# A change to a kernel

A Trainium2 kernel in raw Bass. Each change is traced through the code before it is run; then its result is given, and at the end why.

## The inputs

From the reference program:

~~~python
kernel_name = 'mk_adaln_d1_jaxref_r4_297c4b'
~~~

The reference program's inputs, by name, type and shape:

~~~text
L0_attn_hidden_states: float32 [2, 2048, 256]
L0_attn_ln_gamma: float32 [256]
L0_attn_ln_beta: float32 [256]
L0_attn_W_qkv: float32 [768, 256]
L0_attn_b_qkv: float32 [768]
L0_attn_W_out: float32 [256, 256]
L0_attn_b_out: float32 [256]
L0_ffn_gate_w: float32 [8, 256]
L0_ffn_gate_b: float32 [8]
L0_ffn_w1: float32 [8, 256, 256]
L0_ffn_b1: float32 [8, 256]
L0_ffn_w2: float32 [8, 256, 256]
L0_ffn_b2: float32 [8, 256]
L0_ffn_w3: float32 [8, 256, 256]
L0_ffn_b3: float32 [8, 256]
L0_c: float32 [2, 256]
L0_wmod: float32 [256, 1536]
~~~

## The kernel

This version passes the check below. Parts that the changes do not touch are left out, as marked.

~~~python
import concourse.bass as bass
from concourse import mybir
from contextlib import ExitStack
P = 128
B, S, H = 2, 2048, 256
HEADS, HD = 16, 16
EXPERTS = 8
EPS = 1e-5
FLOOR = 0.25
KC = H // P
CHUNK = 512
CHUNKS = S // CHUNK
TILES = CHUNK // P
STILES = S // P
HEADROWS = B * HEADS
# ... lines 16 to 20 left out
C_COND, C_BQK, C_LNG, C_LNB = 0, 4, 8, 10
# ... lines 22 to 24 left out
R_BV, R_BO, R_GB = 0, H, 2 * H
NROWS = 2 * H + EXPERTS
SA, CA, GA, SB_, CB, GB = range(6)
M_CA, M_SA, M_GA, M_GB = range(4)
def build(nc, x, cols, rows, wmod, wqkv_t, wout_t, gate_t, w1, w2, w3, b3, ident, ident_b, out):
    f32, f32r, bf16, u32 = mybir.dt.float32, mybir.dt.float32r, mybir.dt.bfloat16, mybir.dt.uint32
    ALU, ACT, AX = mybir.AluOpType, mybir.ActivationFunctionType, mybir.AxisListType
    ds = bass.ds
# ... lines 33 to 35 left out
    def sem(name):
        return ctx.enter_context(nc.semaphore(name))
    with ctx:
        q_parts = nc.dram_tensor("q_parts", [PARTS, HEADROWS * HD, S], bf16, kind="Internal").ap()
        k_parts = nc.dram_tensor("k_parts", [PARTS, HEADROWS * HD, S], bf16, kind="Internal").ap()
        xs = sb("xs", [P, B, STILES, H])
        cs = sb("cs", [P, NCOLS])
        rs = sb("rs", [P, NROWS])
        mod = sb("mod", [P, B, 4, H])
        gah = sb("gah", [P, B, 2, H])
        mean1 = sb("mean1", [P, B, STILES])
        rstd1 = sb("rstd1", [P, B, STILES])
        modc = sb("modc", [P, 2, KC, B])
        wout = sb("wout", [P, KC, H])
        gatew = sb("gatew", [P, KC, EXPERTS])
        b3s = sb("b3s", [EXPERTS, H])
        idf = sb("idf", [P, P])
        idb = sb("idb", [P, P], bf16)
        cw = sb("cw", [P, B, STILES, EXPERTS])
        small = sb("small", [P, 384])
        raw = sb("raw", [P, 3, KC, H])
        exb = sb("exb", [P, 2, 2 * KC])
        t3 = sb("t3", [P, 4 * TILES * H])
        at = [0]
# ... lines 60 to 70 stand in the diff
        mneg = piece(4)
        mres = piece(4)
        mres2 = piece(4)
        sig = piece(4)
        free_at_first = piece(3)
        ctx_sum = [piece(TILES * (HD + 1)).rearrange("p (t n) -> p t n", t=TILES) for _ in range(2)]
        rec = [piece(4) for _ in range(B)]
        logits = sb("logits", [P, B, STILES, EXPERTS])
        mparts = [sb(f"mparts{n}", [P, PARTS, TILES], bf16) for n in range(2)]
        mrows = [sb(f"mrows{n}", [PARTS * TILES, P], bf16) for n in range(2)]
        b3g = sb("b3g", [EXPERTS, B, H])
        early = ExitStack()
        def sb_early(name, shape, dt=f32):
            return early.enter_context(nc.sbuf_tensor(name, shape, dt))
        vall = sb_early("vall", [P, HEADROWS * STILES * HD])
        pall = sb_early("pall", [P, STILES * CHUNK])
        q6 = sb_early("q6", [P, 2, S], bf16)
        k6 = sb_early("k6", [P, 2, S], bf16)
# ... lines 89 to 94 stand in the diff
            return late.enter_context(nc.sbuf_tensor(name, shape, dt))
        ht_h = sb_late("ht_h", [P, KC, B, S], f32r)
        ht_l = sb_late("ht_l", [P, KC, B, S], f32r)
        wx_h = sb_late("wx_h", [P, 2, 4, KC, H], f32r)
        wx_l = sb_late("wx_l", [P, 2, 4, KC, H], f32r)
        with nc.sbuf_tensor("call", [P, HEADROWS * STILES * HD], f32) as call:
            pass
        hid_h = sb_late("hid_h", [P, 2, B, KC, CHUNK], f32r)
        hid_l = sb_late("hid_l", [P, 2, B, KC, CHUNK], f32r)
# ... lines 104 to 108 left out
        h_tile = s1[:, 0].rearrange("p b (t f) -> p b t f", f=H)
        y_tile = s1[:, 1].rearrange("p b (t f) -> p b t f", f=H)
        xn_t = s1[:, 2].rearrange("p b (k s) -> p b k s", k=KC)
        wm = call[:, 4096:4096 + KC * 6 * H].rearrange("p (k n) -> p k n", k=KC)
        qk_f = pall[:, 0:4 * CHUNK].rearrange("p (o s) -> p o s", o=4)
        parts = pall[:, 4 * CHUNK:].bitcast(bf16).rearrange("p (b o r s) -> p b o r s", b=B, o=4, r=PARTS)
        rest = acc_sb
        prob = pall[:, :].rearrange("p (k s) -> p k s", s=CHUNK)
        t3v = t3[:, :].rearrange("p (u n) -> p u n", u=4)
        k6f = k6[:, :, :].bitcast(f32)
        wqkv = t3[:, 2 * TILES * H:2 * TILES * H + KC * 3 * H].rearrange("p (k n) -> p k n", k=KC)
        c_tile = [k6f[:, b].rearrange("p (t f) -> p t f", f=H) for b in range(B)]
        z_tile = [t3v[:, b].rearrange("p (t f) -> p t f", f=H) for b in range(B)]
        hc_t = ctx_t = [t3v[:, 2 + b].rearrange("p (k s) -> p k s", k=KC) for b in range(B)]
        cwt = [t3v[0:EXPERTS, 2 + n, 0:CHUNK] for n in range(2)]
        h_full = t3v[:, 0].rearrange("p (n s) -> p n s", n=2)
        cond_b = t3v[:, 0, 0:KC * B * P].rearrange("p (k b n) -> p k b n", k=KC, b=B)
        gtmp = t3v[:, 1, 0:2 * H].rearrange("p (a n) -> p a n", a=2)
# ... lines 127 to 133 stand in the diff
        BACK = [4, 2, 4] + [3] * 12 + [2]
        SCORE, ST = 0, 3
        acc_ps = ps[:, ACC, :]
        ctx_ps = ps[:, MISC, :].rearrange("p (t g n) -> p t g n", t=TILES, g=4)
        mt_ps = ps[0:PARTS * TILES, MISC, 0:P // 2].bitcast(bf16)
        cols_in = sem("cols_in")
        const_in = sem("const_in")
        x_in = [sem(f"x_in{n}") for n in range(2)]
# ... lines 142 to 147 left out
        dve_step = sem("dve_step")
        pool_step = sem("pool_step")
        var_ready = sem("var_ready")
        std_ready = sem("std_ready")
# ... lines 152 to 154 left out
        xr_done = sem("xr_done")
# ... lines 156 to 185 left out
        proj_mm = sem("proj_mm")
        proj_read = sem("proj_read")
        z_ready = sem("z_ready")
        ht_mm = sem("ht_mm")
        ht_ready = sem("ht_ready")
        gate_mm = sem("gate_mm")
        gl_read = sem("gl_read")
        logits_less = sem("logits_less")
        gate_exp = sem("gate_exp")
        cw_done = sem("cw_done")
        cwt_mm = sem("cwt_mm")
# ... lines 197 to 202 stand in the diff
        w_split = sem("w_split")
        h_mm = sem("h_mm")
        relu_out = sem("relu_out")
        low_out = sem("low_out")
        l3_mm = sem("l3_mm")
        l3_out = sem("l3_out")
        o_out = [sem(f"o_out{b}") for b in range(B)]
        CONSTS = 7 * 16
        STEPS = HEADROWS * CHUNKS
# ... lines 212 to 214 left out
        def wait_apart(eng, semaphore, value):
            eng.wait_ge(semaphore, value)
            eng.nop(nofuse=True)
        def on_two(ap, n):
            return ap.unsqueeze(1).to_broadcast([P, n, ap.shape[1]])
        block = ctx.enter_context(nc.Block())
        @block.sync
        def _(sp):
            sp.dma_start(cs[:, :], cols).then_inc(cols_in, 16)
            xv = x.rearrange("b (t p) f -> p b t f", p=P)
            for c in range(CHUNKS):
                for b in range(B):
                    t = ds(c * TILES, TILES)
                    sp.dma_start(xs[:, b, t, :], xv[:, b, t, :]).then_inc(x_in[c > 0], 16)
                if c == 0:
# ... lines 230 to 232 left out
                    sp.dma_start(wout[:, :, :], wout_t.rearrange("(k p) n -> p k n", p=P)).then_inc(const_in, 16)
# ... lines 234 to 237 left out
            with sp.Fori(0, CHUNKS) as c:
                for b in range(B):
                    sp.wait_ge(parts_ready, c * (4 * B) + 4 * (b + 1))
                    for o in range(4):
                        row = (b * KC + o % KC) * P
                        dst = (q_parts, k_parts)[o // KC][:, row:row + P, ds(c * CHUNK, CHUNK)]
                        sp.dma_start(dst.rearrange("r p s -> p r s"), parts[:, b, o]).then_inc(parts_out[b], 16)
            def load_head(g, s):
                for term, (qr, kr) in enumerate(((0, 0), (0, 1), (0, 2), (1, 0), (1, 1), (2, 0))):
                    for dst, src, r in ((q6, q_parts, qr), (k6, k_parts, kr)):
                        sp.dma_start(dst[term * HD:(term + 1) * HD, s, :],
                                     src[r, ds(g * HD, HD), :]).then_inc(head_in[s], 16)
            def load_m(n, par, s, c):
                sp.wait_ge(mt_copied, n + 1)
                for r in range(PARTS):
                    sp.dma_start(q6[TROWS + r:TROWS + r + 1, s, c * CHUNK:(c + 1) * CHUNK],
# ... lines 254 to 270 left out
            with sp.Fori(1, HEADROWS // 2 - 1) as i:
                steps(i, False, False)
            steps(HEADROWS // 2 - 1, False, True)
# ... lines 274 to 277 left out
            with sp.Fori(1, EXPERTS) as e:
# ... lines 279 to 281 left out
            for c in range(CHUNKS):
                for b in range(B):
                    sp.wait_ge(l3_out, 4 * (FLAT - CHUNKS + c + 1) + 2 * (b + 1))
                    t = ds(c * TILES, TILES)
                    sp.dma_start(ov[:, b, t, :], xs[:, b, t, :]).then_inc(o_out[b], 16)
# ... lines 287 to 289 left out
        def _(pe):
# ... lines 291 to 293 left out
            for b in range(B):
                for n in range(3):
                    for k in range(KC):
                        last = mm(ps[:, 3 * b + n, :], cond_b[:, k, b, :], wm[:, k, n * CHUNK:(n + 1) * CHUNK],
                                  start=(k == 0), stop=(k == KC - 1))
            for kind, blk in enumerate((SB_, CB)):
                for f in range(KC):
                    for k in range(KC):
                        col = (kind * KC + f) * B
                        last = mm(ps[:, 6, col:col + B], wm[:, k, blk * H + f * P:blk * H + (f + 1) * P],
# ... lines 304 to 307 left out
            def project(c, first):
                for b in range(B):
# ... lines 310 to 312 left out
                    for k in range(KC):
                        for t in range(TILES):
                            last = nc.tensor.transpose(ps[:, k, t * P:(t + 1) * P],
                                                       y_tile[:, b, t, k * P:(k + 1) * P], idf[:, :])
                    last.then_inc(xt_mm, 1)
                for b in range(B):
                    pe.wait_ge(xn_ready, c * (2 * B) + 2 * (b + 1))
                    for o in range(4):
                        if not (first and b == 0):
                            pe.wait_ge(part1_ready, c * (4 * B) + (4 * b + o - 3))
                        for k in range(KC):
                            last = mm(ps[:, 2 + o, :], wqkv[:, k, o * P:(o + 1) * P], xn_t[:, b, k, :],
                                      start=(k == 0), stop=(k == KC - 1))
                        last.then_inc(qk_mm, 1)
                    for u in range(2):
                        if not (first and b == 0):
                            pe.wait_ge(v_ready, c * (2 * B) + (2 * b + u - 1))
                        for t in (2 * u, 2 * u + 1):
                            for k in range(KC):
                                last = mm(ps[:, 6 + u, (t % 2) * H:(t % 2 + 1) * H],
                                          xn_t[:, b, k, t * P:(t + 1) * P], wqkv[:, k, 2 * H:3 * H],
# ... lines 334 to 336 left out
            with pe.Fori(1, CHUNKS) as c:
                project(c, False)
            def scores(n, s, c, u):
# ... lines 340 to 342 left out
                q0 = c * CHUNK + t * P
                mm(ps[:, SCORE + RING[u], :], q6[0:TROWS, s, q0:q0 + P],
                   k6[0:TROWS, s, kb * CHUNK:(kb + 1) * CHUNK], start=True, stop=True).then_inc(scores_mm, 1)
# ... lines 346 to 349 left out
            def pv(n, s, q):
# ... lines 351 to 353 left out
                for j in range(4):
                    k = 4 * q + j
                    last = mm(ps[32 * j:32 * (j + 1), ACC, :], vs[:, s, k, :], prob[:, k, :],
                              start=(q == 0), stop=(q == QUADS - 1))
                last.then_inc(pv_mm, 1)
            def ctx_out(n, par):
                pe.wait_ge(acc_out, n + 1)
                for t in range(TILES):
                    last = nc.tensor.transpose(ps[:, MISC, t * P:(t + 1) * P], acc_sb[:, par, t * P:(t + 1) * P],
                                               idf[:, :])
                last.then_inc(ctx_mm, 1)
            def steps(i, first, last):
                for s in range(2):
                    for c in range(CHUNKS):
# ... lines 368 to 376 left out
                        for q in range(QUADS):
                            for j in range(4):
# ... lines 379 to 381 left out
                                mm(ps[:, ST + RING[k], :], k6[0:TROWS + PARTS, s, k * P:(k + 1) * P],
                                   q6[0:TROWS + PARTS, s, c * CHUNK:(c + 1) * CHUNK],
# ... lines 384 to 411 left out
            with pe.Fori(1, HEADROWS // 2 - 1) as i:
                steps(i, False, False)
            steps(HEADROWS // 2 - 1, False, True)
# ... lines 415 to 417 left out
            def front(c, first):
                for b in range(B):
# ... lines 420 to 424 left out
                    for k in range(KC):
                        for t in range(TILES):
                            last = nc.tensor.transpose(ps[:, k, t * P:(t + 1) * P],
                                                       c_tile[b][:, t, k * P:(k + 1) * P], idf[:, :])
                    last.then_inc(ct_mm, 1)
                for b in range(B):
                    pe.wait_ge(ct_ready, c * (2 * B) + 2 * (b + 1))
                    if not first:
                        pe.wait_ge(proj_read, c * B + (b - 1))
# ... lines 434 to 440 stand in the diff
                for b in range(B):
                    pe.wait_ge(z_ready, c * B + (b + 1))
                    if not (first and b == 0):
                        pe.wait_ge(ht_ready, c * (2 * B) + 2 * b)
                    for k in range(KC):
                        for t in range(TILES):
                            last = nc.tensor.transpose(ps[:, 6 + k, t * P:(t + 1) * P],
                                                       z_tile[b][:, t, k * P:(k + 1) * P], idf[:, :])
                    last.then_inc(ht_mm, 1)
                for b in range(B):
                    pe.wait_ge(ht_ready, c * (2 * B) + 2 * (b + 1))
                    for t in range(TILES):
                        for k in range(KC):
                            last = mm(ps[:, b, t * EXPERTS:(t + 1) * EXPERTS],
# ... lines 455 to 460 stand in the diff
            with pe.Fori(1, CHUNKS - 1) as c:
# ... lines 462 to 482 stand in the diff
                for k in range(KC):
                    for a, m in ((0, 0), (1, 0), (0, 1)):
                        last = mm(o, stationary[a](k), moving[m](k), start=(n == 0), stop=(n == 3 * KC - 1))
                        n += 1
                return last
            pe.wait_ge(ht_low, B * KC * CHUNKS)
            with pe.Fori(0, EXPERTS // 2) as e2:
                for s in range(2):
                    wait_apart(pe, w_split, e2 * 2 + (s + 1))
                    with pe.Fori(0, CHUNKS) as c:
                        f = e2 * (2 * CHUNKS) + c + s * CHUNKS
                        for b in range(B):
                            for fo in range(KC):
                                pe.wait_ge(relu_out, f * 8 + (2 * b + fo + 1))
                                three(ps[:, 2 * b + fo, :],
                                      [lambda k, w=w: w[:, s, 0, k, fo * P:(fo + 1) * P] for w in (wx_h, wx_l)],
                                      [lambda k, h=h: h[:, k, b, ds(c * CHUNK, CHUNK)] for h in (ht_h, ht_l)]
                                      ).then_inc(h_mm, 1)
                        for b in range(B):
                            pe.wait_ge(low_out, f * 8 + (2 * b + 4))
                            for fo in range(KC):
                                three(ps[:, 2 * b + fo, :],
                                      [lambda k, w=w: w[:, s, 1, k, fo * P:(fo + 1) * P] for w in (wx_h, wx_l)],
                                      [lambda k, h=h: h[:, 0, b, k, :] for h in (hid_h, hid_l)]).then_inc(h_mm, 1)
                        for b in range(B):
                            pe.wait_ge(low_out, f * 8 + (4 + 2 * b + 4))
                            for u in range(2):
                                pe.wait_ge(l3_out, f * 4 + (2 * b + u + 1))
                                for t in (2 * u, 2 * u + 1):
                                    last = three(ps[:, 4 + 2 * b + u, (t % 2) * H:(t % 2 + 1) * H],
# ... lines 513 to 517 left out
        def _(act):
            act.wait_ge(cols_in, 16)
            nc.scalar.activation(sig, cs[:, C_COND:C_COND + 4], ACT.Exp, scale=-1.0).then_inc(sig_done, 1)
            act.wait_ge(const_in, CONSTS)
            def root(nth, b):
                act.wait_ge(var_ready, nth + 1)
                nc.scalar.activation(std[b], var[b], ACT.Sqrt).then_inc(std_ready, 1)
            def transposed(c, b):
                act.wait_ge(xt_mm, c * B + (b + 1))
                for k in range(KC):
                    nc.scalar.activation(xn_t[:, b, k, :], ps[:, k, :], ACT.Identity,
                                         scale=cs[:, C_LNG + k:C_LNG + k + 1],
                                         bias=cs[:, C_LNB + k:C_LNB + k + 1]).then_inc(xn_ready, 1)
            def projected(c, b, first):
                if not first:
                    act.wait_ge(parts_out[b], c * (16 * 4))
                for o in range(4):
# ... lines 535 to 537 left out
                    bias = cs[:, C_BQK + o:C_BQK + o + 1]
                    nc.scalar.activation(qk_f[:, o, :], ps[:, 2 + o, :], ACT.Identity, bias=bias)
                    nc.scalar.activation(parts[:, b, o, 0, :], ps[:, 2 + o, :], ACT.Identity,
                                         bias=bias).then_inc(part1_ready, 1)
            def pair(c, first, last):
                nth = c * (2 * B) + 2 * B
                transposed(c, 0)
                transposed(c, 1)
                for b in range(B):
                    if not last:
                        root(nth + b, b)
                for b in range(B):
                    projected(c, b, first)
                    if not last:
                        root(nth + (B + b), b)
# ... lines 553 to 555 left out
            with act.Fori(1, CHUNKS - 1) as c:
                pair(c, False, False)
            pair(CHUNKS - 1, False, True)
            def acc_copy(n, par):
                act.wait_ge(pv_mm, (n + 1) * QUADS)
                nc.scalar.activation(acc_sb[:, par, :], acc_ps, ACT.Copy).then_inc(acc_out, 1)
            def m_copy(n, par, fresh, in_place):
# ... lines 563 to 565 left out
                nc.scalar.activation(mrows[par][:, :], mt_ps, ACT.Copy).then_inc(mt_copied, 1)
            def steps(i, first, last):
                for s in range(2):
                    for c in range(CHUNKS):
                        n = i * (2 * CHUNKS) + (s * CHUNKS + c)
                        step0 = first and s == 0 and c == 0
                        for k in range(STILES):
# ... lines 573 to 575 left out
                            nc.scalar.activation(prob[:, k, :], ps[:, ST + RING[k], :], ACT.Exp,
                                                 scale=HD ** -0.5).then_inc(exp_done, 1)
# ... lines 578 to 589 left out
            with act.Fori(1, HEADROWS // 2 - 1) as i:
                steps(i, False, False)
            steps(HEADROWS // 2 - 1, False, True)
# ... lines 593 to 595 left out
            def front(c):
                for b in range(B):
                    if not (isinstance(c, int) and c == 0):
                        wait_apart(act, ct_mm, (c - 1) * B + (b + 1))
                    nc.scalar.activation(c_tile[b].rearrange("p t (h d) -> p h t d", d=HD),
                                         ctx_h[:, b, :, ds(c * TILES, TILES), :], ACT.Copy).then_inc(c_copied, 1)
                for b in range(B):
                    act.wait_ge(ct_mm, c * B + (b + 1))
                    if not (isinstance(c, int) and c < 2):
                        act.wait_ge(gate_mm, (c - 2) * B + (b + 1))
                        act.wait_ge(ht_low, (c - 2) * (B * KC) + KC * (b + 1))
# ... lines 607 to 632 stand in the diff
                    act.wait_ge(b3_mm, m - 1)
                nc.scalar.activation(cwt[m % 2], ps[0:EXPERTS, 6 + m % 2, :], ACT.Copy).then_inc(cwt_ready, 1)
            act.wait_ge(acc_init, B * CHUNKS)
            with act.Fori(0, EXPERTS // 2) as e2:
                for s in range(2):
                    with act.Fori(0, CHUNKS) as c:
                        f = e2 * (2 * CHUNKS) + c + s * CHUNKS
                        for j in range(8):
                            l, b, fo = j // 4, j // 2 % 2, j % 2
                            bank, bias = ps[:, 2 * b + fo, :], exb[:, s, KC * l + fo:KC * l + fo + 1]
                            act.wait_ge(h_mm, f * 8 + (j + 1))
                            nc.scalar.activation(hid_h[:, l, b, fo, :], bank, ACT.Relu, bias=bias)
                            act.wait_ge(low_out, f * 8 + (j + 1))
                            nc.scalar.activation(h_full[:, j % 2, :], bank, ACT.Relu,
                                                 bias=bias).then_inc(relu_out, 1)
        @block.vector
        def _(dve):
            v = nc.vector
            count = [0]
            def step(ins):
                ins.then_inc(dve_step, 1)
                count[0] += 1
                dve.wait_ge(dve_step, count[0])
            v.memset(vs[:, :, :, :], 0.0).then_inc(dve_step, 1)
            v.memset(k6[96:128, :, :], 1.0)
            dve.wait_ge(dve_step, 1)
            count[0] = 1
            v.memset(vs[:, :, :, HD:HD + 1], 1.0).then_inc(fixed_done, 1)
            dve.wait_ge(cols_in, 16)
            dve.wait_ge(sig_done, 1)
            step(v.tensor_scalar(mneg, sig, 1.0, None, ALU.add))
            step(v.reciprocal(mres, mneg))
            step(v.tensor_tensor(silu, mres, cs[:, C_COND:C_COND + 4], ALU.mult))
            for k in range(KC):
                v.tensor_copy(cond_b[:, k], silu[:, k * B:(k + 1) * B].unsqueeze(2).to_broadcast([P, B, P])
# ... lines 668 to 693 stand in the diff
                return xs[:, b, ds(t, 1), :].rearrange("p t f -> p (t f)")
            def first_norm(c, b, at):
                normalise(lambda t: x_tile(b, c * TILES + t), b, at, c * (2 * B) + b)
                v.tensor_copy(mean1[:, b, ds(c * TILES, TILES)], mv[b][:, :, 0])
                v.tensor_copy(rstd1[:, b, ds(c * TILES, TILES)], rstd[b])
                for t in range(TILES):
                    last = centred(h_tile[:, b, t, :], x_tile(b, c * TILES + t), b, t)
                last.then_inc(ln1_done, 1)
            def second_norm(c, b, at):
                wait_apart(dve, h_ready, c * B + (b + 1))
                normalise(lambda t: h_tile[:, b, t, :], b, at, c * (2 * B) + (B + b))
                for t in range(TILES):
                    last = centred(y_tile[:, b, t, :], h_tile[:, b, t, :], b, t)
                last.then_inc(y_ready, 1)
            def split(c, b, at):
                for o in range(4):
                    dve.wait_ge(rest_ready, c * (4 * B) + (4 * b + o + 1))
                    v.tensor_copy(parts[:, b, o, 1, :], rest[:, o % 2, :]).then_inc(dve_step, 1)
                    dve.wait_ge(dve_step, at + o + 1)
                    v.tensor_tensor(parts[:, b, o, 2, :], rest[:, o % 2, :], parts[:, b, o, 1, :],
                                    ALU.subtract).then_inc(parts_ready, 1)
                for u in range(2):
                    dve.wait_ge(v_mm, c * (2 * B) + (2 * b + u + 1))
                    v.tensor_tensor(
                        v_heads[:, b * HEADS:(b + 1) * HEADS, ds(c * TILES + 2 * u, 2), :].rearrange(
                            "p h t d -> p t h d"),
                        ps[:, 6 + u, :].rearrange("p (t h d) -> p t h d", t=2, d=HD),
                        on_two(rs[:, R_BV:R_BV + H], 2).rearrange("p t (h d) -> p t h d", d=HD),
                        ALU.add).then_inc(v_ready, 1)
            NORMS, SPLITS = 2 * B * LN, B * 4
            def pair(c, at, last):
                if not last:
                    for b in range(B):
                        first_norm(c + 1, b, at + b * LN)
                at += 0 if last else B * LN
                for b in range(B):
                    split(c, b, at)
                    at += 4
                    if not last:
                        second_norm(c + 1, b, at)
                        at += LN
            dve.wait_ge(x_in[0], 16 * B)
            base = count[0]
            for b in range(B):
                first_norm(0, b, base + b * LN)
            count[0] = base + B * LN
            dve.wait_ge(mod_mm, 1)
            dve.wait_ge(const_in, CONSTS)
            for b in range(B):
                def blk(i):
                    return ps[:, 3 * b + i // 2, (i % 2) * H:(i % 2 + 1) * H]
                v.tensor_scalar(mod[:, b, M_CA], blk(CA), 1.0, None, ALU.add)
                v.tensor_copy(mod[:, b, M_SA], blk(SA))
                for m, i in ((M_GA, GA), (M_GB, GB)):
                    v.tensor_scalar(gtmp[:, 0], blk(i), 0.0, 2.0, ALU.is_ge, ALU.mult)
                    step(v.tensor_scalar(gtmp[:, 1], blk(i), -1.0, FLOOR, ALU.mult, ALU.max))
                    step(v.tensor_tensor(gtmp[:, 1], blk(i), gtmp[:, 1], ALU.max))
                    step(v.scalar_tensor_tensor(mod[:, b, m], gtmp[:, 0], -1.0, gtmp[:, 1], ALU.add, ALU.mult))
                v.tensor_tensor(gah[:, b, 0], mod[:, b, M_GA], mod[:, b, M_CA], ALU.mult)
                step(v.tensor_tensor(gtmp[:, 0], mod[:, b, M_SA], rs[:, R_BO:R_BO + H], ALU.add))
                step(v.tensor_tensor(gah[:, b, 1], gtmp[:, 0], mod[:, b, M_GA], ALU.mult))
                v.tensor_tensor(b3g[:, b], b3s[:, :], mod[0:EXPERTS, b, M_GB], ALU.mult)
            cview = ps[:, 6, 0:2 * KC * B].rearrange("p (m k b) -> p m k b", m=2, k=KC)
            v.tensor_copy(modc[:, 0], cview[:, 0])
            v.tensor_scalar(modc[:, 1], cview[:, 1], 1.0, None, ALU.add).then_inc(mod_done, 1)
            dve.wait_ge(mod_done, 1)
            dve.wait_ge(x_in[1], 16 * B * (CHUNKS - 1))
            base = count[0]
            for b in range(B):
                second_norm(0, b, base + b * LN)
            base += B * LN
            with dve.Fori(0, CHUNKS - 1) as c:
                pair(c, c * (NORMS + SPLITS) + base, False)
            base += (NORMS + SPLITS) * (CHUNKS - 1)
            pair(CHUNKS - 1, base, True)
            base += SPLITS
            def maximum(n, par, o):
# ... lines 771 to 773 left out
                v.tensor_reduce(mx[par][:, o // 4, o % 4:o % 4 + 1], ps[:, SCORE + RING[o], :],
# ... lines 775 to 780 left out
            def context_sum(n, par):
# ... lines 782 to 784 left out
                v.tensor_reduce(ctx_sum[par], ctx_ps[:, :, :, 0:HD + 1].rearrange("p t g n -> p t n g"),
                                AX.X, ALU.add).then_inc(ctx_read, 1)
            def context_rec(n, par):
                dve.wait_ge(ctx_read, n + 1)
                v.reciprocal(rec[par], ctx_sum[par][:, :, HD]).then_inc(rec_ready, 1)
# ... lines 790 to 805 left out
                    maximum(n, n, o)
                if n == 0:
                    top(0, 0, True)
            steps(0, True, False)
            with dve.Fori(1, HEADROWS // 2 - 1) as i:
                steps(i, False, False)
            steps(HEADROWS // 2 - 1, False, True)
# ... lines 813 to 850 stand in the diff
            def over(a):
                return a.unsqueeze(2).to_broadcast(wide)
            iota = on_two(cs[:, C_IOTA:C_IOTA + EXPERTS], NT)
            left, where, one, two = gate_t5
            top, at_top, total, inv = gate_s
            dve.wait_ge(gl_read, B * CHUNKS)
            step(v.tensor_reduce(top, gate_p, AX.X, ALU.max))
            v.tensor_tensor(gate_p, gate_p, over(top), ALU.subtract).then_inc(logits_less, 1)
            dve.wait_ge(gate_exp, 1)
            step(v.tensor_reduce(total, gate_p, AX.X, ALU.add))
            step(v.reciprocal(inv, total))
            step(v.tensor_tensor(left, gate_p, over(inv), ALU.mult))
            step(v.tensor_copy(gate_p, left))
            for chosen in (one, two):
                step(v.tensor_reduce(top, left, AX.X, ALU.max))
                step(v.tensor_tensor(where, left, over(top), ALU.is_lt))
                step(v.scalar_tensor_tensor(where, where, float(EXPERTS), iota, ALU.mult, ALU.add))
                step(v.tensor_reduce(at_top, where, AX.X, ALU.min))
                step(v.tensor_tensor(chosen, iota, over(at_top), ALU.is_equal))
                if chosen is one:
                    step(v.scalar_tensor_tensor(left, one, -2.0, left, ALU.mult, ALU.add))
            v.tensor_tensor(one, one, gate_p[:, :, 0:1].to_broadcast(wide), ALU.mult)
            step(v.tensor_tensor(two, two, gate_p[:, :, 1:2].to_broadcast(wide), ALU.mult))
            v.tensor_tensor(cw[:, :, :, :].rearrange("p b t e -> p (b t) e"), one, two,
                            ALU.add).then_inc(cw_done, 1)
            for m in range(B * CHUNKS):
                b, c = m // CHUNKS, m % CHUNKS
                dve.wait_ge(b3_mm, m + 1)
                for u in range(2):
                    xt = xs[:, b, c * TILES + 2 * u:c * TILES + 2 * u + 2, :]
                    last = v.tensor_tensor(xt, xt, ps[:, 2 + 2 * (m % 2) + u, :].rearrange(
                        "p (t f) -> p t f", f=H), ALU.add)
                last.then_inc(acc_init, 1)
            dve.wait_ge(acc_init, B * CHUNKS)
# ... lines 885 to 887 left out
            with dve.Fori(0, EXPERTS // 2) as e2:
                for s in range(2):
                    with dve.Fori(0, CHUNKS) as c:
                        f = e2 * (2 * CHUNKS) + c + s * CHUNKS
                        for j in range(8):
                            l, b, fo = j // 4, j // 2 % 2, j % 2
                            dve.wait_ge(relu_out, f * 8 + (4 + j + 1))
                            v.tensor_tensor(hid_l[:, l, b, fo, :], h_full[:, j % 2, :],
                                            hid_h[:, l, b, fo, :].bitcast(f32), ALU.subtract).then_inc(low_out, 1)
                        for b in range(B):
                            for u in range(2):
                                dve.wait_ge(l3_mm, f * 4 + (2 * b + u + 1))
                                for t in (2 * u, 2 * u + 1):
                                    tile = xs[:, b, ds(c * TILES + t, 1), :].rearrange("p t f -> p (t f)")
                                    w = cw[:, b, ds(c * TILES + t, 1), ds(e2 * 2 + s, 1)].rearrange(
                                        "p t e -> p (t e)")
                                    last = v.scalar_tensor_tensor(
                                        tile, ps[:, 4 + 2 * b + u, (t % 2) * H:(t % 2 + 1) * H], w, tile,
                                        ALU.mult, ALU.add)
                                last.then_inc(l3_out, 1)
        @block.gpsimd
        def _(pool):
            g = nc.gpsimd
            pool.wait_ge(mod_done, 1)
            def modulate(c, b, at):
                h = h_tile[:, b]
                pool.wait_ge(ln1_done, c * B + (b + 1))
                g.tensor_tensor(h, h, on_two(mod[:, b, M_CA], TILES), ALU.mult).then_inc(pool_step, 1)
                pool.wait_ge(pool_step, at + 1)
                g.tensor_tensor(h, h, on_two(mod[:, b, M_SA], TILES), ALU.add).then_inc(h_ready, 1)
            def leave(c, b, first):
                for o in range(4):
# ... lines 920 to 922 left out
                    g.tensor_tensor(rest[:, o % 2, :], qk_f[:, o, :], parts[:, b, o, 0, :],
                                    ALU.subtract).then_inc(rest_ready, 1)
# ... lines 925 to 932 left out
            with pool.Fori(1, CHUNKS - 1) as c:
                pair(c, False, False)
            pair(CHUNKS - 1, False, True)
            base = B * CHUNKS
            def stage_v(gi, s):
                g.tensor_copy(vs[:, s, :, 0:HD], v_heads[:, ds(gi, 1), :, :].rearrange(
                    "p g t d -> p (g t) d")).then_inc(v_staged, 1)
            def residual(i):
                for b in range(B):
                    x_t = xs[:, b, ds(i * 1, 1), :].rearrange("p t f -> p (t f)")
                    r = xr[:, b]
                    wide = [P, H]
                    chain = ((r, x_t, mean1[:, b, ds(i * 1, 1)].to_broadcast(wide), ALU.subtract),
                             (r, r, rstd1[:, b, ds(i * 1, 1)].to_broadcast(wide), ALU.mult),
                             (r, r, gah[:, b, 0], ALU.mult), (r, r, gah[:, b, 1], ALU.add))
# ... lines 948 to 950 left out
                    ins = g.tensor_tensor(x_t, x_t, r, ALU.add)
                ins.then_inc(xr_done, 1)
            STEP = 5
            def m_prepare(n, par, fresh):
                at = n * STEP + base
# ... lines 956 to 959 left out
                g.tensor_scalar(mneg, mtop[par], -1.0, None, ALU.mult).then_inc(pool_step, 1)
                wait_apart(pool, pool_step, at + 1)
                g.tensor_copy(pa[:, 0, :], mneg).then_inc(pool_step, 1)
                pool.wait_ge(pool_step, at + 2)
                g.tensor_tensor(mres, mneg, pa[:, 0, :], ALU.subtract).then_inc(pool_step, 1)
                wait_apart(pool, pool_step, at + 3)
                g.tensor_copy(pa[:, 1, :], mres).then_inc(pool_step, 1)
                pool.wait_ge(pool_step, at + 4)
                g.tensor_tensor(mres2, mres, pa[:, 1, :], ALU.subtract).then_inc(pool_step, 1)
                wait_apart(pool, pool_step, at + 5)
                g.tensor_copy(pa[:, 2, :], mres2).then_inc(m_parts, 1)
            def context(n, par):
                wait_apart(pool, rec_ready, n + 1)
                g.tensor_tensor(ctx_q[:, ds(n * TILES, TILES), :], ctx_sum[par][:, :, 0:HD],
                                rec[par].unsqueeze(2).to_broadcast([P, TILES, HD]),
                                ALU.mult).then_inc(ctx_done, 1)
# ... lines 976 to 983 left out
                        if not (last and s == 1 and c == CHUNKS - 1):
                            m_prepare(n + 1, (c + 1) % 2, first and s == 0 and c == 0)
                        if not (first and s == 0 and c < 2):
                            context(n - 2, c % 2)
                        if s == 0 and c == 2:
                            residual(i)
            pool.wait_ge(v_ready, 2 * B * CHUNKS)
# ... lines 991 to 1002 stand in the diff
                wait_apart(pool, raw_in, (e + 1) * (3 * 16))
                g.tensor_copy(exb[:, s, :], cs[:, ds(C_EB + e * (2 * KC), 2 * KC)])
                n = 0
                for slot in range(2):
                    g.tensor_copy(wx_h[:, s, slot], raw[:, slot]).then_inc(w_step, 1)
                    wait_apart(pool, w_step, at + (n + 1))
                    g.tensor_tensor(wx_l[:, s, slot], raw[:, slot], wx_h[:, s, slot].bitcast(f32),
                                    ALU.subtract).then_inc(w_step, 1)
                    n += 2
                for b in range(B):
                    pool.wait_ge(w_step, at + n)
                    g.tensor_tensor(w3g, raw[:, 2], on_two(mod[:, b, M_GB], KC), ALU.mult).then_inc(w_step, 1)
                    wait_apart(pool, w_step, at + (n + 1))
                    g.tensor_copy(wx_h[:, s, 2 + b], w3g).then_inc(w_step, 1)
                    pool.wait_ge(w_step, at + (n + 2))
                    g.tensor_tensor(wx_l[:, s, 2 + b], w3g, wx_h[:, s, 2 + b].bitcast(f32),
                                    ALU.subtract).then_inc(w_split if b else w_step, 1)
# ... lines 1020 to 1028 stand in the diff
def kernel(**inputs):
    import ml_dtypes
    import numpy as np
    from concourse import bacc
    from concourse.bass_utils import run_bass_kernel_spmd
    a = {n.replace("L0_", ""): np.asarray(v) for n, v in inputs.items()}
    def columns(v):
        return v.reshape(-1, KC, P).transpose(2, 0, 1).reshape(P, -1)
# ... lines 1037 to 1039 left out
    cols = np.concatenate([cond, columns(a["attn_b_qkv"][:2 * H]), columns(a["attn_ln_gamma"]),
                           columns(a["attn_ln_beta"]), columns(np.stack([a["ffn_b1"], a["ffn_b2"]], axis=1)),
                           repeated(np.arange(EXPERTS, dtype=np.float32))], axis=1)
    rows = np.concatenate([repeated(a["attn_b_qkv"][2 * H:]), repeated(a["attn_b_out"]),
# ... lines 1044 to 1055 left out
    out = nc.dram_tensor("out", (B, S, H), mybir.dt.float32, kind="ExternalOutput").ap()
    build(nc, out=out, **aps)
    return run_bass_kernel_spmd(nc, [arrays], core_ids=[0]).results[0]["out"]
~~~

## The check

Each version is built for the chip and then run in the instruction-level simulator with its race detector on. The run must end, and the outputs must be finite and agree with the reference within bounds. A version can fail by a data race, a semaphore race, a deadlock, NaN or inf, wrong values, a read of memory that it has not written, or a refusal by the build. The simulator fills memory that was never written with NaN and refuses most reads of bytes that still belong to an earlier tile.

## Change 1, to the kernel above

~~~diff
--- before.py
+++ after.py
@@ -60,11 +60,11 @@
         def piece(n):
             at[0] += n
             return small[:, at[0] - n:at[0]]
-        stats = [piece(TILES * 6).rearrange("p (t n) -> p t n", n=6) for _ in range(B)]
-        mv = [piece(TILES * 2).rearrange("p (t n) -> p t n", n=2) for _ in range(B)]
-        rstd = [piece(TILES) for _ in range(B)]
-        var = [piece(TILES) for _ in range(B)]
-        std = [piece(TILES) for _ in range(B)]
+        stats2 = piece(B * TILES * 6).rearrange("p (t n) -> p t n", n=6)
+        mv2 = piece(B * TILES * 2).rearrange("p (t n) -> p t n", n=2)
+        rstd2, var2, std2 = (piece(B * TILES) for _ in range(3))
+        stats, mv, rstd, var, std = ([a[:, b * TILES:(b + 1) * TILES] for b in range(B)]
+                                     for a in (stats2, mv2, rstd2, var2, std2))
         mx = [piece(16).rearrange("p (t n) -> p t n", n=4) for _ in range(2)]
         silu = piece(4)
         mtop = [piece(4) for _ in range(2)]
@@ -89,6 +89,7 @@
         vs = sb_early("vs", [P, 2, STILES, VW])
         acc_sb = sb_early("acc_sb", [P, 2, CHUNK])
         xr = sb_early("xr", [P, B, H])
+        wog = sb_early("wog", [P, B, KC, H])
         early.close()
         late = ExitStack()
         def sb_late(name, shape, dt=f32):
@@ -127,7 +128,7 @@
         gate_t5 = [t3v[:, 0, n * 256:(n + 1) * 256].rearrange("p (t e) -> p t e", e=EXPERTS) for n in range(4)]
         gate_p = logits[:, :, :, :].rearrange("p b t e -> p (b t) e")
         gate_s = [t3v[:, 1, n * 32:(n + 1) * 32] for n in range(4)]
-        w3g = t3v[:, 1, 0:KC * H].rearrange("p (k f) -> p k f", k=KC)
+        w3g = gah[:, 0, :, :]
         ps = ctx.enter_context(nc.psum_tensor("ps", [P, 8, CHUNK], f32))
         MISC, ACC = 7, 6
         RING = [u % 3 for u in range(15)] + [1]
@@ -197,6 +198,8 @@
         cwt_ready = sem("cwt_ready")
         b3_mm = sem("b3_mm")
         acc_init = sem("acc_init")
+        wog_ready = sem("wog_ready")
+        ht_high = sem("ht_high")
         ht_low = sem("ht_low")
         raw_in = sem("raw_in")
         w_step = sem("w_step")
@@ -434,7 +437,7 @@
                     for t in range(TILES):
                         for k in range(KC):
                             last = mm(ps[:, 2 + 2 * b + t // 2, (t % 2) * H:(t % 2 + 1) * H],
-                                      ctx_t[b][:, k, t * P:(t + 1) * P], wout[:, k, :],
+                                      ctx_t[b][:, k, t * P:(t + 1) * P], wog[:, b, k, :],
                                       start=(k == 0), stop=(k == KC - 1))
                     last.then_inc(proj_mm, 1)
             def back(c, first):
@@ -455,6 +458,7 @@
                                       hc_t[b][:, k, t * P:(t + 1) * P], gatew[:, k, :],
                                       start=(k == 0), stop=(k == KC - 1))
                     last.then_inc(gate_mm, 1)
+            pe.wait_ge(wog_ready, B)
             front(0, True)
             front(1, False)
             back(0, True)
@@ -462,21 +466,25 @@
                 front(c + 1, False)
                 back(c, False)
             back(CHUNKS - 1, False)
-            for m in range(B * CHUNKS):
+            def cw_transpose(m):
                 b, c = m // CHUNKS, m % CHUNKS
-                pe.wait_ge(cw_done, 1)
                 if m >= 2:
                     pe.wait_ge(cwt_ready, m - 1)
                 for t in range(TILES):
                     last = nc.tensor.transpose(ps[0:EXPERTS, 6 + m % 2, t * P:(t + 1) * P],
                                                cw[:, b, c * TILES + t, :], idf[:, :])
                 last.then_inc(cwt_mm, 1)
+            pe.wait_ge(cw_done, 1)
+            cw_transpose(0)
+            for m in range(B * CHUNKS):
+                if m + 1 < B * CHUNKS:
+                    cw_transpose(m + 1)
                 pe.wait_ge(cwt_ready, m + 1)
                 if m >= 2:
                     pe.wait_ge(acc_init, m - 1)
                 for t in range(TILES):
                     last = mm(ps[:, 2 + 2 * (m % 2) + t // 2, (t % 2) * H:(t % 2 + 1) * H],
-                              cwt[m % 2][:, t * P:(t + 1) * P], b3g[:, b, :], start=True, stop=True)
+                              cwt[m % 2][:, t * P:(t + 1) * P], b3g[:, m // CHUNKS, :], start=True, stop=True)
                 last.then_inc(b3_mm, 1)
             def three(o, stationary, moving):
                 n = 0
@@ -607,26 +615,29 @@
                     for k in range(KC):
                         nc.scalar.activation(ctx_t[b][:, k, :], ps[:, k, :], ACT.Copy).then_inc(ct_ready, 1)
             def back(c):
-                for b in range(B):
-                    act.wait_ge(var_ready, c * B + (2 * B * CHUNKS + b + 1))
-                    nc.scalar.activation(std[b], var[b], ACT.Sqrt).then_inc(std_ready, 1)
+                act.wait_ge(var_ready, c + (2 * B * CHUNKS + 1))
+                nc.scalar.activation(std2, var2, ACT.Sqrt).then_inc(std_ready, 1)
                 for b in range(B):
                     wait_apart(act, ht_mm, c * B + (b + 1))
                     for k in range(KC):
-                        args = dict(bias=modc[:, 0, k, b:b + 1], scale=modc[:, 1, k, b:b + 1])
-                        nc.scalar.activation(ht_h[:, k, b, ds(c * CHUNK, CHUNK)], ps[:, 6 + k, :],
-                                             ACT.Identity, **args)
                         nc.scalar.activation(hc_t[b][:, k, :], ps[:, 6 + k, :], ACT.Identity,
-                                             **args).then_inc(ht_ready, 1)
+                                             bias=modc[:, 0, k, b:b + 1],
+                                             scale=modc[:, 1, k, b:b + 1]).then_inc(ht_ready, 1)
+                    wait_apart(act, ht_ready, c * (B * KC) + (b + 1) * KC)
+                    for k in range(KC):
+                        nc.scalar.activation(ht_h[:, k, b, ds(c * CHUNK, CHUNK)], hc_t[b][:, k, :],
+                                             ACT.Copy).then_inc(ht_high, 1)
             front(0)
             front(1)
             back(0)
             with act.Fori(1, CHUNKS - 1) as c:
                 front(c + 1)
                 back(c)
+            act.wait_ge(ht_low, (CHUNKS - 1) * (B * KC))
             back(CHUNKS - 1)
             act.wait_ge(logits_less, 1)
             nc.scalar.activation(gate_p, gate_p, ACT.Exp).then_inc(gate_exp, 1)
+            act.wait_ge(ht_low, B * KC * CHUNKS)
             for m in range(B * CHUNKS):
                 act.wait_ge(cwt_mm, m + 1)
                 if m >= 2:
@@ -668,26 +679,33 @@
                               ).then_inc(cond_done, 1)
             LN = 7
             def normalise(src, b, at, nth):
-                for t in range(TILES):
-                    last = v.bn_stats(stats[b][:, t, :], src(t))
+                if b is None:
+                    st, ag, rt, vr, sd = stats2, mv2, rstd2, var2, std2
+                else:
+                    st, ag, rt, vr, sd = stats[b], mv[b], rstd[b], var[b], std[b]
+                tiles = B * TILES if b is None else TILES
+                for t in range(tiles):
+                    last = v.bn_stats(st[:, t, :], src(t))
                 last.then_inc(dve_step, 1)
                 wait_apart(dve, dve_step, at + 1)
-                for t in range(TILES):
-                    last = v.bn_aggr(mv[b][:, t, :], stats[b][:, t, :])
+                for t in range(tiles):
+                    last = v.bn_aggr(ag[:, t, :], st[:, t, :])
                 last.then_inc(dve_step, 1)
                 dve.wait_ge(dve_step, at + 2)
-                v.tensor_scalar(var[b], mv[b][:, :, 1], EPS, None, ALU.add).then_inc(var_ready, 1)
+                v.tensor_scalar(vr, ag[:, :, 1], EPS, None, ALU.add).then_inc(var_ready, 1)
                 dve.wait_ge(std_ready, nth + 1)
-                v.reciprocal(rstd[b], std[b]).then_inc(dve_step, 1)
+                v.reciprocal(rt, sd).then_inc(dve_step, 1)
                 dve.wait_ge(dve_step, at + 3)
-                v.tensor_tensor(std[b], rstd[b], rstd[b], ALU.mult).then_inc(dve_step, 1)
+                v.tensor_tensor(sd, rt, rt, ALU.mult).then_inc(dve_step, 1)
                 dve.wait_ge(dve_step, at + 4)
-                v.tensor_tensor(std[b], std[b], var[b], ALU.mult).then_inc(dve_step, 1)
+                v.tensor_tensor(sd, sd, vr, ALU.mult).then_inc(dve_step, 1)
                 dve.wait_ge(dve_step, at + 5)
-                v.tensor_scalar(std[b], std[b], -0.5, 1.5, ALU.mult, ALU.add).then_inc(dve_step, 1)
+                v.tensor_scalar(sd, sd, -0.5, 1.5, ALU.mult, ALU.add).then_inc(dve_step, 1)
                 dve.wait_ge(dve_step, at + 6)
-                v.tensor_tensor(rstd[b], rstd[b], std[b], ALU.mult).then_inc(dve_step, 1)
+                v.tensor_tensor(rt, rt, sd, ALU.mult).then_inc(dve_step, 1)
                 dve.wait_ge(dve_step, at + 7)
+            def normalise_pair(src, at, nth):
+                normalise(lambda t: src(t // TILES, t % TILES), None, at, nth)
             def centred(dst, src, b, t):
                 return v.tensor_scalar(dst, src, mv[b][:, t, 0:1], rstd[b][:, t:t + 1], ALU.subtract, ALU.mult)
             def x_tile(b, t):
@@ -813,38 +831,34 @@
             for n in (STEPS - 2, STEPS - 1):
                 context_sum(n, n % 2)
                 context_rec(n, n % 2)
-            def proj_add(c, b, at):
-                dve.wait_ge(proj_mm, c * B + (b + 1))
-                for u in range(2):
-                    last = v.tensor_tensor(z_tile[b][:, 2 * u:2 * u + 2, :],
-                                           ps[:, 2 + 2 * b + u, :].rearrange("p (t f) -> p t f", f=H),
-                                           on_two(mod[:, b, M_GA], 2), ALU.mult)
-                last.then_inc(proj_read, 1)
-                dve.wait_ge(proj_read, c * B + (b + 1))
-                xt = xs[:, b, ds(c * TILES, TILES), :]
-                v.tensor_tensor(xt, xt, z_tile[b], ALU.add).then_inc(dve_step, 1)
-                wait_apart(dve, dve_step, at + 1)
-                normalise(lambda t: x_tile(b, c * TILES + t), b, at + 1, c * B + (2 * B * CHUNKS + b))
-                for t in range(TILES):
-                    last = centred(z_tile[b][:, t, :], x_tile(b, c * TILES + t), b, t)
-                last.then_inc(z_ready, 1)
-            per = B * (1 + LN)
-            dve.wait_ge(xr_done, HEADROWS // 2)
-            with dve.Fori(0, CHUNKS) as c:
-                for b in range(B):
-                    proj_add(c, b, c * per + (base + b * (1 + LN)))
-                for b in range(B):
-                    for k in range(KC):
-                        dve.wait_ge(ht_ready, c * (B * KC) + (b * KC + k + 1))
-                        t = ds(c * CHUNK, CHUNK)
-                        v.tensor_tensor(ht_l[:, k, b, t], hc_t[b][:, k, :], ht_h[:, k, b, t].bitcast(f32),
-                                        ALU.subtract).then_inc(ht_low, 1)
+            def proj_add(c, at):
+                for b in range(B):
+                    dve.wait_ge(proj_mm, c * B + (b + 1))
+                    for u in range(2):
+                        xt = xs[:, b, ds(c * TILES + 2 * u, 2), :]
+                        last = v.tensor_tensor(xt, xt, ps[:, 2 + 2 * b + u, :].rearrange("p (t f) -> p t f", f=H),
+                                               ALU.add)
+                    last.then_inc(proj_read, 1)
+                wait_apart(dve, proj_read, c * B + B)
+                normalise_pair(lambda b, t: x_tile(b, c * TILES + t), at, c + 2 * B * CHUNKS)
+                for b in range(B):
+                    for t in range(TILES):
+                        last = centred(z_tile[b][:, t, :], x_tile(b, c * TILES + t), b, t)
+                    last.then_inc(z_ready, 1)
+            def gate_logits(c):
                 for b in range(B):
                     dve.wait_ge(gate_mm, c * B + (b + 1))
                     v.tensor_tensor(logits[:, b, ds(c * TILES, TILES), :],
                                     ps[:, b, 0:TILES * EXPERTS].rearrange("p (t e) -> p t e", e=EXPERTS),
                                     on_two(rs[:, R_GB:R_GB + EXPERTS], TILES), ALU.add).then_inc(gl_read, 1)
-            base += per * CHUNKS
+            dve.wait_ge(xr_done, HEADROWS // 2)
+            proj_add(0, base)
+            with dve.Fori(1, CHUNKS) as c:
+                gate_logits(c - 1)
+                wait_apart(dve, ht_mm, c * B)
+                proj_add(c, c * LN + base)
+            gate_logits(CHUNKS - 1)
+            base += LN * CHUNKS
             count[0] = base
             NT = B * STILES
             wide = [P, NT, EXPERTS]
@@ -991,12 +1005,21 @@
             pool.wait_ge(fixed_done, 1)
             stage_v(0, 0)
             m_prepare(0, 0, True)
+            for b in range(B):
+                g.tensor_tensor(wog[:, b], wout[:, :, :], on_two(mod[:, b, M_GA], KC), ALU.mult).then_inc(wog_ready, 1)
             steps(0, True, False)
             with pool.Fori(1, HEADROWS // 2 - 1) as i:
                 steps(i, False, False)
             steps(HEADROWS // 2 - 1, False, True)
             for n in (STEPS - 2, STEPS - 1):
                 context(n, n % 2)
+            with pool.Fori(0, CHUNKS) as c:
+                for b in range(B):
+                    for k in range(KC):
+                        pool.wait_ge(ht_high, c * (B * KC) + (b * KC + k + 1))
+                        t = ds(c * CHUNK, CHUNK)
+                        g.tensor_tensor(ht_l[:, k, b, t], hc_t[b][:, k, :], ht_h[:, k, b, t].bitcast(f32),
+                                        ALU.subtract).then_inc(ht_low, 1)
             def split_expert(e, s, at):
                 if not (isinstance(e, int) and e < 2):
                     wait_apart(pool, l3_mm, (e - 1) * (4 * CHUNKS))
@@ -1020,9 +1043,9 @@
                     n += 3
             PER = 9
             pool.wait_ge(ctx_done, STEPS)
-            pool.wait_ge(acc_init, B * CHUNKS)
-            for e in range(2):
-                split_expert(e, e, e * PER)
+            split_expert(0, 0, 0)
+            pool.wait_ge(proj_mm, B * CHUNKS)
+            split_expert(1, 1, PER)
             with pool.Fori(1, EXPERTS // 2) as e2:
                 for s in range(2):
                     split_expert(e2 * 2 + s, s, e2 * (2 * PER) + s * PER)
~~~

### Trace

1. Hunks in order.
- `stats2`, `mv2`, `rstd2`, `var2`, `std2`: one piece of `small` each, with per-b views over them.
- `wog` [P,2,2,256] f32 (4 KiB), last in the early stack.
- `w3g` moves from `t3v[:, 1]` to `gah[:, 0]`.
- New semaphores `wog_ready`, `ht_high`.
- PE: projection reads `wog[:, b, k, :]`; waits `wog_ready` 2; `cw_transpose(m + 1)` is issued ahead, banks 6/7.
- ACT: one Sqrt per chunk; `hc_t` from PSUM, then `ht_h` from `hc_t`; new waits on `ht_low`.
- DVE: paired norm; `proj_add` adds PSUM to `xs`; `gate_logits` is split out; the `ht_l` subtraction is gone.
- Pool: writes `wog`, writes `ht_l`; `split_expert(0)` and `(1)` no longer wait on `acc_init`.

2. Small pieces. The old sizes were 2·24, 2·8 and 3·2·4 columns; the new are 48, 16 and 3·8. The total is equal. `a[:, b*4:(b+1)*4]` slices tiles in 2-D and 3-D alike, so `mv[b][:, t, 0:1]` still addresses tile t of b. Closed.

3. Where does `wog` sit? Early offsets in KiB: vall 0-32, pall 32-64, q6 64-72, k6 72-80, vs from 80, acc_sb, xr, `wog`. The PV output spans 32 partitions per `vs[:, s, k, :]`, so VW is 32 and vs takes 4: vs 80-84, acc_sb 84-88, xr 88-90, `wog` 90-94. Late: ht_h 0-32, ht_l 32-64, wx_h 64-80, wx_l 80-96, call/hid 96-128. So `wog` ends below call and raises no peak. It overlaps only wx_l with s=1 (88-96).

4. Can a split overwrite `wog` while PE reads it? `split_expert(0, 0, 0)` writes wx_h 64-72 and wx_l 80-88: q6, vs, acc_sb. Their last readers precede the last `ctx_mm`, then `ctx_read`, `rec_ready`, and Pool's own `ctx_done` at STEPS. `split_expert(1, 1, PER)` writes 72-80 (k6, which is `c_tile`) and 88-96. `pool.wait_ge(proj_mm, B * CHUNKS)` requires 8, the last projection, and PE matmuls complete in program order, so all transposes of `c_tile` are done too. Closed.

5. `wog` contents. Pool reads `wout` and `mod`; DVE waited `const_in` before signalling `mod_done`, which Pool waits for. Shapes are [P,2,256] against `on_two(mod[...], KC)`, [P,2,256]. Everything is SBUF, so Pool may touch it. PE waits `wog_ready` 2. Scaling output columns of `wout` by GA equals scaling the product, so `xs += PSUM` matches the old `z_tile` product added to `xs`. Two batches have their own copies.

6. `w3g` on `gah[:, 0, :, :]`, [P,2,256]. Readers of `gah` are the Pool residual ops only, all issued before and covered by Pool's own wait for `ctx_done` at STEPS. `gah` is dead after that. Within a split, the b=1 write waits `w_step` at+7, after the b=0 subtraction. Increments are 4+3+2 = 9 = PER. The old place would have met `gate_s`; the new one does not.

7. Norm counts. The first phase leaves `var_ready` and `std_ready` at 16. For c=0, ACT waits 17 and DVE waits `std_ready` nth+1 = 17; c=1: 18; c=3: 20. One increment each per chunk. `dve_step`: seven per chunk, at = base + 7c, waits at+1 to at+7, and `base += LN * CHUNKS`. The extra step of the old addition is gone and `LN` is 7. Counts agree.

8. `proj_add`. Both b add PSUM into `xs`; `wait_apart(dve, proj_read, c*B + B)` orders the additions before bn_stats: 2, 4, 6, 8. PE front(c) waits `proj_read` c·2+(b−1), which is chunk c−1's b, before reusing banks 2-5. `xs` comes from the Pool residual, waited by `xr_done` 16.

9. Does `z_tile` get overwritten under PE's transposes? Before proj_add(c) comes `wait_apart(dve, ht_mm, c * B)`: c=1 requires 2, both transposes of chunk 0; c=3 requires 6. Closed. For `gate_t5` and `gate_s`, `gl_read` 8 implies `gate_mm` 8, after all transposes.

10. Banks 0/1. Gate matmuls of back(c) write them; DVE `gate_logits(c-1)` reads. It runs before proj_add(c), whose `z_ready` PE waits for ahead of back(c)'s gate. That also covers back(2) then back(3), which have no front between. Front(2)'s transposes over gate(0) depend on waits at lines 420 to 424, left out and unchanged; DVE still increments `gl_read` with the same counts, per b.

11. `hc_t` and `ctx_t` share `t3v[:, 2+b]`. ACT order: front 0, front 1, back 0, front 2, back 1, front 3, back 2, back 3.
- back(0) writes over ctx(1): `ht_mm` 1 follows front(1)'s projections on PE.
- front(2) over hc(0): waits `gate_mm` (b+1) and `ht_low` 2(b+1). front(3): plus 2 and plus 4.
- back(3) over hc(2): `act.wait_ge(ht_low, 12)` covers Pool; `ht_mm` 7 follows gate(2) on PE.
- `cwt` over hc(3): `ht_low` 16 is waited, and `logits_less` follows `gate_mm` 8.
ACT's own read into `ht_h` waits `ht_ready` c·4+2(b+1), all incremented by ACT before. Pool waits `ht_high` one by one.

12. Targets of the new writers. `ht_h` covers vall, last read by Pool's `stage_v`, passed through `v_staged` and PV to ACT. `ht_l` covers pall, last written by ACT Exp and read by PE; Pool's wait on `ht_high` comes after `ht_mm`, hence after both.

13. Is there a cycle? ACT front(2) needs Pool `ht_low` 2; Pool has `ht_high` from ACT back(0), already issued. DVE gate_logits(0) needs PE back(0), which needs ACT back(0), which needs `var_ready` 17 from proj_add(0). DVE proj_add(1) needs PE front(1), which needs `proj_read` from chunk 0. Before back(3), `ht_low` 12 needs `ht_high` 12 from back(0..2). Pool waits `proj_mm` 8 only after its loop, and PE has passed that point by then. No cycle.

14. `cw_transpose`. m=1 is issued before `cwt_ready` 1: bank 7, free since `ht_ready` 16 was waited. m=2 waits `cwt_ready` 1 for bank 6. m=7, issued at trip 6, waits 6. ACT copy m waits `b3_mm` m−1, and PE issues b3(m−2) two trips earlier: copy 2 needs b3(0), issued before trip 1. `cw_done` is waited once, before all. `b3g[:, m // CHUNKS, :]` uses the right batch.

15. Early splits. `exb` has no earlier reader. `raw` is waited through `raw_in` (e+1)·48; the SP loads at 274 to 281 are left out and their guard is not visible. Experts from 2 on wait `l3_mm`. PE waits `w_split` per expert.

16. Weighing. No hunk leaves an unpaired access or a count mismatch. The riskiest new access is the wx_l write for s=1 over `wog`, closed by `pool.wait_ge(proj_mm, B * CHUNKS)`; next is `hc_t` in back(3), closed by the wait for `ht_low` 12. The remaining doubt lies in left-out waits. The forecast is a pass.

Verdict before the run: it passes the check (chance of passing: 88 in 100).

### Result

The version passed the check.

## Why change 1 passed

A near version failed with a data race:

~~~text
RaceCondition: Single-core race (core 0)
WRITE(t3) without proper synchronization with prior op READ(t3) which is Pool instruction #1153, but this WRITE is only synchronized with Pool instructions through #1152.
Prior Instruction I-9399 :  PL TensorTensor out=[dt.float32r@ht_l_set:R[Pool_tmp_9406][[8192, 128], [1, 512]]] in=[dt.float32@t3_set+2048:[[4096, 128], [1, 512]], dt.float32@ht_h_set:R[Pool_tmp_9404][[8192, 128], [1, 512]]] op=AluOpType.subtract  update:S[ht_low]++1
[cut]
~~~

From that version to this one:

~~~diff
--- before.py
+++ after.py
@@ -634,4 +634,5 @@
                 front(c + 1)
                 back(c)
+            act.wait_ge(ht_low, (CHUNKS - 1) * (B * KC))
             back(CHUNKS - 1)
             act.wait_ge(logits_less, 1)
~~~

The weakest place is the scratch `hc_t[b]` = `t3v[:, 2 + b]`, which ACT refills for the last chunk. Pool now reads it for `ht_l`. The order on ACT ends front 3, back 2, back 3. `front(3)` waits `ht_low` up to 4 + 4 = 8, which covers Pool's reads of chunks 0 and 1 only. No further front stands between back 2 and back 3, so nothing else orders Pool's reads of hc(2) before back(3) overwrites them. `ht_mm` only shows that PE is past gate(2). `act.wait_ge(ht_low, (CHUNKS - 1) * (B * KC))` requires 12, all subtractions of chunks 0 to 2.

The near version lacked that line. Its message names Pool's `subtract` into `ht_l_set`, reading `t3_set+2048`. Each u of `t3v` holds 1024 elements, so 2048 is `hc_t[0][:, 0, :]`. The writer is not named. It is likely ACT's first `hc_t` write of back(3), with chunk 2's first subtraction as the unsynchronised read.

Before the change DVE made `ht_l` before the next `proj_add`, so `z_ready`, and through it `ht_mm`, already covered that read. Moving the subtraction to Pool removed this. The deciding rule, that ACT must be ordered after Pool's read, here by a wait on Pool's increment, before rewriting what Pool reads, comes from the code and the message.

On a chip. No chip run of this version is shown, and a pass in the simulator leaves that open.

The trace in hindsight. The forecast was right. Step 11 decided it: it lists the ACT order, counts the front waits, and closes back(3) over hc(2) with `ht_low` 12, the line whose absence gave the near version's race. Step 16 ranks the `wx_l` write over `wog` first and this one second; the near run shows only that the second is real without its line. Step 3 infers VW as 32 from the PV output, since its definition is left out. Step 10 (front(2) over the unread gate logits in banks 0 and 1) and step 15 (the guard on `raw`) rested on left-out waits; the pass settles both for the simulator only.

To carry over. When a read of a reused scratch buffer moves to another engine, recount the writer's waits for every refill, above all the last trip peeled out of a software pipeline, where the wait carried by the next front is missing.
